# A change to a kernel

A Trainium2 kernel in Tile for eight cores. Each change is traced through the code before it is run; then its result is given, and at the end why.

## The inputs

From the reference program:

~~~python
kernel_name = 'mk_audio_tower_d1_tok_audfeat768_r4_4eade9'
~~~

The reference program's inputs, by name, type and shape, before any split over the cores:

~~~text
x: bfloat16 [128, 125, 192]
L0_tok_gamma: bfloat16 [192]
L0_tok_beta: bfloat16 [192]
L0_tok_w: bfloat16 [192]
L0_tok_b: bfloat16 [1]
L0_attn_w_qkv: bfloat16 [192, 2304]
L0_attn_w_out: bfloat16 [768, 192]
L0_attn_b_out: bfloat16 [192]
L0_ffn_shared_gate: bfloat16 [192, 384]
L0_ffn_shared_up: bfloat16 [192, 384]
L0_ffn_shared_down: bfloat16 [384, 192]
L0_ffn_routed_gate: bfloat16 [3, 192, 384]
L0_ffn_routed_up: bfloat16 [3, 192, 384]
L0_ffn_routed_down: bfloat16 [3, 384, 192]
L0_ffn_router_w: bfloat16 [192, 3]
L0_ffn_routing_bias: bfloat16 [3]
~~~

## The kernel

This version passes the check below.

~~~python
import numpy as np
import ml_dtypes
from contextlib import ExitStack
import concourse.bass as bass
import concourse.tile as tile
from concourse import mybir
BF = mybir.dt.bfloat16
F32 = mybir.dt.float32
I32 = mybir.dt.int32
ACT = mybir.ActivationFunctionType
ALU = mybir.AluOpType
AX = mybir.AxisListType
ET = mybir.EngineType
NB, NT, KP, D = 16, 125, 87, 192
H, DH, E, I = 12, 64, 3, 384
HP = H // 2
INNER = H * DH
GB = 4
NG = NB // GB
GT = GB * KP
CH = 116
NCH = GT // CH
EPS = 1e-5
BIG = 1e26
TAB = "exp_and_others"
TAB0 = "natural_log_exp_and_others"
def input_shard_spec():
    return {"x": (("core_a", "core_b", "hbm"), None, None)}
def kernel(tc, ins, outs):
    nc = tc.nc
    out = outs[0]
    x = ins["x"]
    ident_np = np.eye(128, dtype=np.float32).astype(ml_dtypes.bfloat16)
    iota_np = np.broadcast_to(np.arange(KP, dtype=np.float32), (128, KP)).astype(ml_dtypes.bfloat16)
    cb_np = np.concatenate([ident_np, iota_np], axis=1)
    tri_np = np.where(np.arange(NT)[None, :] < np.arange(128)[:, None], -1e-30, 0.0).astype(np.float32)
    cb_d = nc.inline_tensor(np.ascontiguousarray(cb_np), name="cbf")
    tri_d = nc.inline_tensor(tri_np, name="ctri")
    with ExitStack() as es:
        cp = es.enter_context(tc.sbuf_pool(name="const", bufs=1))
        wk = es.enter_context(tc.sbuf_pool(name="work", bufs=2))
        pp = es.enter_context(tc.psum_pool(name="ps", bufs=8))
        es.enter_context(tc.manual_schedule(engines={ET.PE, ET.Activation, ET.DVE, ET.Pool}))
        TT = nc.vector.tensor_tensor
        STT = nc.vector.scalar_tensor_tensor
        TS = nc.vector.tensor_scalar
        MM = nc.tensor.matmul
        def ps(dtype=F32):
            return pp.tile([128, 512 if dtype == F32 else 1024], dtype, name="bank", tag="bank")
        dma = nc.sync.dma_start
        cb = cp.tile([128, 128 + KP], BF, name="cb")
        tri = cp.tile([128, NT], F32, name="tri")
        x_sb = cp.tile([128, NB, D], BF, name="x_sb")
        gb = cp.tile([128, 3, D], BF, name="gb")
        b0 = cp.tile([128, 1], BF, name="b0")
        xv = x[:, :, :].rearrange("b n d -> n b d")
        def load_x(g):
            dma(out=x_sb[:NT, g * GB:(g + 1) * GB, :], in_=xv[:, g * GB:(g + 1) * GB, :])
        load_x(0)
        dma(out=gb[:, 0, :], in_=ins["L0_tok_gamma"][:].partition_broadcast(128))
        dma(out=gb[:, 1, :], in_=ins["L0_tok_w"][:].partition_broadcast(128))
        dma(out=cb[:, :], in_=cb_d[:, :])
        dma(out=tri[:, :], in_=tri_d[:, :])
        dma(out=gb[:, 2, :], in_=ins["L0_tok_beta"][:].partition_broadcast(128))
        dma(out=b0[:, :], in_=ins["L0_tok_b"][:].partition_broadcast(128))
        wqkv = cp.tile([128, 2, 3 * INNER], BF, name="wqkv")
        dma(out=wqkv[:, 0, :], in_=ins["L0_attn_w_qkv"][0:128, :])
        dma(out=wqkv[64:128, 1, :], in_=ins["L0_attn_w_qkv"][128:192, :])
        load_x(1)
        load_x(2)
        load_x(3)
        ident = cb[:, 0:128]
        iota = cb[:, 128:128 + KP]
        dma(out=x_sb[NT:NT + 1, :, :], in_=ins["L0_attn_b_out"][:].partition_broadcast(NB).unsqueeze(0))
        wo = cp.tile([128, HP, D], BF, name="wo")
        dma(out=wo[:, :, :], in_=ins["L0_attn_w_out"][:, :].rearrange("(a p) d -> p a d", p=128))
        rw = cp.tile([128, 3, E], BF, name="rw")
        rwd = ins["L0_ffn_router_w"]
        dma(out=rw[:, 0, :], in_=rwd[0:128, :])
        dma(out=rw[0:64, 1, :], in_=rwd[128:192, :])
        dma(out=rw[64:128, 1, :], in_=rwd[0:64, :])
        dma(out=rw[:, 2, :], in_=rwd[64:192, :])
        rb = cp.tile([128, E], BF, name="rb")
        dma(out=rb[:, :], in_=ins["L0_ffn_routing_bias"][:].partition_broadcast(128))
        wgu = cp.tile([128, 2, 2, 4, I], BF, name="wgu")
        for j, nm in enumerate(("gate", "up")):
            s = ins["L0_ffn_shared_" + nm]
            r = ins["L0_ffn_routed_" + nm]
            dma(out=wgu[:, 0, j, 0, :], in_=s[0:128, :])
            dma(out=wgu[0:64, 1, j, 0, :], in_=s[128:192, :])
            dma(out=wgu[:, 0, j, 1:4, :], in_=r[:, 0:128, :].rearrange("e k i -> k e i"))
            dma(out=wgu[0:64, 1, j, 1:4, :], in_=r[:, 128:192, :].rearrange("e k i -> k e i"))
        wd = cp.tile([128, 4, 3, D], BF, name="wd")
        dma(out=wd[:, 0, :, :], in_=ins["L0_ffn_shared_down"][:, :].rearrange("(a p) d -> p a d", p=128))
        dma(out=wd[:, 1:4, :, :].rearrange("p e a d -> p (e a) d"),
            in_=ins["L0_ffn_routed_down"][:, :, :].rearrange("e (a p) d -> p (e a) d", p=128))
        ones = cp.tile([128, 1], BF, name="ones")
        P = cp.tile([128, NB, 2 * CH + KP], BF, name="P")
        V1 = [cp.tile([128, GB, H, DH + 1], BF, name=f"V{i}") for i in range(2)]
        zz = cp.tile([128, NB, 2, H], F32, name="zz")
        fl = cp.tile([128, 1], F32, name="fl")
        epst = cp.tile([128, 1], F32, name="epst")
        nc.gpsimd.memset(epst[:, :], EPS)
        mhalf = cp.tile([128, GB], F32, name="mhalf")
        nmr = cp.tile([128, GB], F32, name="nmr")
        nc.gpsimd.memset(mhalf[:, :], -0.5)
        nc.gpsimd.memset(P[96:128, 0:GB, CH:CH + KP], 1.0)
        nc.vector.memset(wqkv[0:64, 1, :], 0.0)
        nc.vector.memset(V1[0][:, :, :, DH:], 1.0)
        nc.vector.memset(P[:, :, 0:CH], 0.0)
        nc.gpsimd.memset(P[96:128, GB:2 * GB, CH:CH + KP], 1.0)
        nc.gpsimd.memset(V1[1][:, :, :, DH:], 1.0)
        nc.gpsimd.memset(ones[:, :], 1.0)
        nc.gpsimd.memset(fl[:, :], 0.0)
        nc.gpsimd.memset(P[:, 0:GB, CH + KP:], 0.0)
        nc.gpsimd.memset(P[96:128, 2 * GB:, CH:CH + KP], 1.0)
        def fills():
            nc.gpsimd.memset(P[:, GB:, CH + KP:], 0.0)
            nc.gpsimd.memset(wgu[64:128, 1, :, :, :].bitcast(F32), 0.0)
            nc.gpsimd.tensor_scalar(out=wd[:].rearrange("p e a d -> p (e a d)"),
                                    in0=wd[:].rearrange("p e a d -> p (e a d)"), scalar1=0.5, scalar2=None, op0=ALU.mult)
        nc.scalar.preload_act_table_set(TAB0)
        gw = cp.tile([128, D], F32, name="gw")
        junk = cp.tile([128, 2, D], F32, name="junk")
        gsum = cp.tile([128, 1], F32, name="gsum")
        bsum = cp.tile([128, 1], F32, name="bsum")
        csum = cp.tile([128, 1], F32, name="csum")
        xn = cp.tile([128, NB, D], BF, name="xn")
        rank = cp.tile([128, NB], F32, name="rank")
        sc = cp.tile([128, NB], F32, name="sc")
        rstd = cp.tile([128, NB], F32, name="rstd")
        mv = cp.tile([128, NB, 2], F32, name="mv")
        G = [dict() for _ in range(NG)]
        def rsqrt(o, var, tmp):
            nc.gpsimd.tensor_scalar(out=tmp, in0=var, scalar1=EPS, scalar2=None, op0=ALU.add)
            nc.gpsimd.tensor_tensor(out=o, in0=tmp, in1=mhalf[:o.shape[0], 0:o.shape[1]], op=ALU.pow)
        ticks = [0]
        due = {}
        def defer(d, f):
            due.setdefault(ticks[0] + d, []).append(f)
        def run(fs):
            for f in fs:
                ticks[0] += 1
                for q in due.pop(ticks[0], []):
                    q()
                f()
        def flush():
            while due:
                ticks[0] += 1
                for q in due.pop(ticks[0], []):
                    q()
        def sel_a(g):
            bs = range(g * GB, (g + 1) * GB)
            gs = slice(g * GB, (g + 1) * GB)
            n = NT
            dot = wk.tile([128, GB], F32, name="dot")
            st = wk.tile([128, GB, 6], F32, name="st")
            t = wk.tile([128, 6, GB], F32, name="tsm")
            s3 = wk.tile([128, 3, GB], BF, name="s3")
            G[g]["s3"] = s3
            mean, var = mv[:n, gs, 0], mv[:n, gs, 1]
            for i, b in enumerate(bs):
                nc.vector.bn_stats(out=st[:n, i, :], in_=x_sb[:n, b, :])
                if i > 0:
                    nc.vector.bn_aggr(out=mv[:n, b - 1, :], in_=st[:n, i - 1, :])
            if g == 0:
                STT(out=gw[:], in0=gb[:, 0, :], scalar=1.0, in1=gb[:, 1, :], op0=ALU.mult, op1=ALU.mult, accum_out=gsum[:])
            nc.vector.bn_aggr(out=mv[:n, bs[-1], :], in_=st[:n, GB - 1, :])
            if g == 0:
                nc.scalar.activation(out=t[:n, 5], in_=var, func=ACT.Ln, bias=epst[:n, 0:1])
                nc.scalar.activation(out=t[:n, 0], in_=t[:n, 5], func=ACT.Exp, scale=-0.5)
                nc.scalar.preload_act_table_set(TAB)
            else:
                TS(out=t[:n, 5], in0=var, scalar1=EPS, scalar2=None, op0=ALU.add)
                ib = wk.tile([128, GB], I32, name="ib")
                TS(out=ib[:n], in0=t[:n, 5].bitcast(I32), scalar1=1, scalar2=None, op0=ALU.arith_shift_right)
                TS(out=t[:n, 0].bitcast(I32), in0=ib[:n], scalar1=-1, scalar2=0x5f375a86, op0=ALU.mult, op1=ALU.add)
                for _ in range(2):
                    TT(out=t[:n, 1], in0=t[:n, 0], in1=t[:n, 0], op=ALU.mult)
                    STT(out=t[:n, 2], in0=t[:n, 1], scalar=-0.5, in1=t[:n, 5], op0=ALU.mult, op1=ALU.mult)
                    STT(out=t[:n, 0], in0=t[:n, 2], scalar=1.5, in1=t[:n, 0], op0=ALU.add, op1=ALU.mult)
            for i, b in enumerate(bs):
                STT(out=junk[:n, i % 2], in0=x_sb[:n, b, :], scalar=1.0, in1=gw[:n], op0=ALU.mult, op1=ALU.mult,
                    accum_out=dot[:n, i:i + 1])
                if g == 0 and i == 0:
                    TS(out=gsum[:], in0=gsum[:], scalar1=-1.0, scalar2=None, op0=ALU.mult)
            def rest():
                TT(out=t[:n, 1], in0=t[:n, 0], in1=t[:n, 0], op=ALU.mult)
                STT(out=t[:n, 2], in0=var, scalar=EPS, in1=t[:n, 1], op0=ALU.add, op1=ALU.mult)
                TS(out=t[:n, 2], in0=t[:n, 2], scalar1=-0.5, scalar2=1.5, op0=ALU.mult, op1=ALU.add)
                TT(out=rstd[:n, gs], in0=t[:n, 0], in1=t[:n, 2], op=ALU.mult)
                STT(out=t[:n, 3], in0=mean, scalar=gsum[:n, 0:1], in1=dot[:n, :], op0=ALU.mult, op1=ALU.add)
                if g == 0:
                    STT(out=nmr[:n], in0=mean, scalar=-1.0, in1=rstd[:n, gs], op0=ALU.mult, op1=ALU.mult)
                    STT(out=junk[:, 0], in0=gb[:, 2, :], scalar=1.0, in1=gb[:, 1, :], op0=ALU.mult, op1=ALU.mult,
                        accum_out=bsum[:])
                    TT(out=csum[:], in0=bsum[:], in1=b0[:], op=ALU.add)
                TT(out=t[:n, 4], in0=t[:n, 3], in1=rstd[:n, gs], op=ALU.mult)
                TS(out=sc[:n, gs], in0=t[:n, 4], scalar1=csum[:n, 0:1], scalar2=None, op0=ALU.add)
                nc.vector.tensor_copy(out=s3[:n, 0], in_=sc[:n, gs])
                TT(out=t[:n, 5], in0=sc[:n, gs], in1=s3[:n, 0], op=ALU.subtract)
                nc.vector.tensor_copy(out=s3[:n, 1], in_=t[:n, 5])
                TT(out=s3[:n, 2], in0=t[:n, 5], in1=s3[:n, 1], op=ALU.subtract)
                for i, b in enumerate(bs):
                    if g == 0:
                        nc.scalar.activation(out=xn[:n, b, :], in_=x_sb[:n, b, :], func=ACT.Identity,
                                             scale=rstd[:n, b:b + 1], bias=nmr[:n, i:i + 1])
                    else:
                        nc.gpsimd.tensor_scalar(out=xn[:n, b, :], in0=x_sb[:n, b, :], scalar1=mv[:n, b, 0:1],
                                                scalar2=rstd[:n, b:b + 1], op0=ALU.subtract, op1=ALU.mult)
            rest()
        def sel_b(g):
            bs = range(g * GB, (g + 1) * GB)
            n = NT
            s3 = G[g]["s3"]
            srow = ps()
            for i, b in enumerate(bs):
                for k in range(3):
                    MM(srow[:n, i * n:(i + 1) * n], lhsT=s3[:n, k, i:i + 1].to_broadcast([n, n]),
                       rhs=ident[:n, :n], start=(k == 0), stop=(k == 2))
            jk = wk.tile([128, NT], BF, name="jk")
            for i, b in enumerate(bs):
                STT(out=jk[:n], in0=srow[:n, i * n:(i + 1) * n], scalar=sc[:n, b:b + 1], in1=tri[:n],
                    op0=ALU.subtract, op1=ALU.is_gt, accum_out=rank[:n, b:b + 1])
                TS(out=P[:n, b, CH:CH + KP], in0=iota[:n], scalar1=rank[:n, b:b + 1], scalar2=None, op0=ALU.is_equal)
        def sel_c(g):
            n = NT
            G[g]["xnT"] = xnT = wk.tile([128, 2, GT], BF, name="xnT")
            for k in range(2):
                gx = ps()
                for i in range(GB):
                    b = g * GB + i
                    MM(gx[:, i * KP:(i + 1) * KP], lhsT=xn[:n, b, k * 64:k * 64 + 128], rhs=P[:n, b, CH:CH + KP],
                       start=True, stop=True)
                if k == 0 or g > 0:
                    nc.scalar.copy(out=xnT[:, k, :], in_=gx[:, 0:GT])
                else:
                    nc.vector.tensor_copy(out=xnT[:, k, :], in_=gx[:, 0:GT])
        def alloc_qkv(g):
            G[g]["qT"] = wk.tile([128, HP, GT], BF, name="qT")
            G[g]["kT"] = wk.tile([128, HP, GT], BF, name="kT")
            G[g]["oT"] = wk.tile([128, HP, GT], BF, name="oT")
        def qk_unit(g, p):
            xnT = G[g]["xnT"]
            for j in range(2):
                t = ps()
                e0 = j * INNER + p * 128
                for k in range(2):
                    MM(t[:, 0:GT], lhsT=wqkv[:, k, e0:e0 + 128], rhs=xnT[:, k, :], start=(k == 0), stop=(k == 1))
                if j == 0:
                    nc.scalar.copy(out=G[g]["qT"][:, p, :], in_=t[:, 0:GT])
                else:
                    (nc.scalar.copy if p % 2 else nc.vector.tensor_copy)(out=G[g]["kT"][:, p, :], in_=t[:, 0:GT])
        def v_unit(g, b):
            xnT = G[g]["xnT"]
            bs = slice(b * KP, (b + 1) * KP)
            for j in range(2):
                t = ps()
                e0 = 2 * INNER + j * 384
                for k in range(2):
                    MM(t[:KP, 0:384], lhsT=xnT[:, k, bs], rhs=wqkv[:, k, e0:e0 + 384], start=(k == 0), stop=(k == 1))
                nc.scalar.copy(out=V1[g % 2][:KP, b, j * 6:(j + 1) * 6, 0:DH],
                               in_=t[:KP, 0:384].rearrange("p (h d) -> p h d", h=6))
        def qkv_units(g):
            alloc_qkv(g)
            return [lambda p=p: qk_unit(g, p) for p in range(HP)] + [lambda b=b: v_unit(g, b) for b in range(GB)]
        def at_r(g, u, mx=False):
            qT, kT = G[g]["qT"], G[g]["kT"]
            b, hf = divmod(u, 2)
            bs = slice(b * KP, (b + 1) * KP)
            w = 3 * KP
            def scores(T, a, bb, start):
                for j in range(3):
                    for par in range(2):
                        r = slice(par * 64, par * 64 + 64)
                        MM(T[par][:KP, j * KP:(j + 1) * KP], lhsT=a[r, hf * 3 + j, bs], rhs=bb[r, hf * 3 + j, bs],
                           start=start, stop=True, skip_group_check=not start)
            if mx:
                S = [ps(), ps()]
                scores(S, qT, kT, True)
                nm = wk.tile([128, 2, 3], BF, name="nm", bufs=1)
                for par in range(2):
                    nc.vector.tensor_reduce(out=nm[:KP, par], in_=S[par][:KP, 0:w].rearrange("p (j m) -> p j m", j=3),
                                            axis=AX.X, op=ALU.max, negate=True)
            T = [ps(), ps()]
            if mx:
                for par in range(2):
                    for j in range(3):
                        MM(T[par][:KP, j * KP:(j + 1) * KP], lhsT=nm[:KP, par, j:j + 1].to_broadcast([KP, KP]),
                           rhs=ident[:KP, :KP], start=(j == 0), stop=False, skip_group_check=True)
            scores(T, kT, qT, not mx)
            at = wk.tile([128, 2, w], BF, name="at", bufs=4)
            for par in range(2):
                nc.scalar.activation(out=at[:KP, par, :], in_=T[par][:KP, 0:w], func=ACT.Exp, scale=DH ** -0.5)
            G[g]["at", u] = at
        def at_c(g, u):
            at = G[g]["at", u]
            b, hf = divmod(u, 2)
            O = ps()
            for j in range(3):
                for par in range(2):
                    i = 2 * j + par
                    MM(O[:KP, i * (DH + 1):(i + 1) * (DH + 1)], lhsT=at[:KP, par, j * KP:(j + 1) * KP],
                       rhs=V1[g % 2][:KP, b, hf * 6 + i, :], start=True, stop=True)
            if hf == 0:
                G[g]["o", b] = wk.tile([128, H, DH], BF, name="o", bufs=3)
            Ov = O[:KP, 0:6 * (DH + 1)].rearrange("p (h d) -> p h d", h=6)
            hs = slice(hf * 6, hf * 6 + 6)
            z = zz[:KP, g * GB + b, :, hs]
            nc.vector.tensor_copy(out=z[:, 0], in_=Ov[:, :, DH])
            nc.vector.reciprocal(out=z[:, 1], in_=z[:, 0])
            TT(out=G[g]["o", b][:KP, hs, :], in0=Ov[:, :, 0:DH], in1=z[:, 1].unsqueeze(2).to_broadcast([KP, 6, DH]), op=ALU.mult)
        def at_x(g, b):
            o = G[g]["o", b]
            tp = ps(BF)
            for p in range(HP):
                nc.tensor.transpose(tp[:, p * 88:p * 88 + KP], in_=o[:KP, 2 * p:2 * p + 2, :].rearrange("p h d -> p (h d)"),
                                    identity=ident[:KP, :KP])
            nc.scalar.copy(out=G[g]["oT"][:, :, b * KP:(b + 1) * KP], in_=tp[:, 0:HP * 88].rearrange("p (a n) -> p a n", a=HP)[:, :, 0:KP])
        def alloc_ffn(g):
            G[g]["h"] = wk.tile([128, NCH, D], F32, name="h")
            G[g]["hn"] = wk.tile([128, NCH, 2 * D], BF, name="hn", bufs=1)
            G[g]["hnT"] = wk.tile([128, 3, GT], BF, name="hnT")
            G[g]["lp"] = None
        def wout(g, c):
            n = CH
            hp = ps()
            hs = hp[:n, 0:D]
            t0 = g * GT + c * CH
            bl = list(range(t0 // KP, (t0 + CH - 1) // KP + 1))
            for i, b in enumerate(bl):
                o = CH + t0 - b * KP
                MM(hs, lhsT=P[:NT + 1, b, o:o + CH], rhs=x_sb[:NT + 1, b, :], start=(i == 0), stop=False)
            for p in range(HP):
                MM(hs, lhsT=G[g]["oT"][:, p, c * CH:(c + 1) * CH], rhs=wo[:, p, :], start=False, stop=(p == HP - 1))
            st = wk.tile([128, 6], F32, name="st2")
            nc.vector.bn_stats(out=st[:n, :], in_=hs)
            nc.scalar.copy(out=G[g]["h"][:n, c, :], in_=hs)
            m2 = wk.tile([128, 4], F32, name="m2", bufs=3)
            nc.vector.bn_aggr(out=m2[:n, 0:2], in_=st[:n, :])
            rsqrt(m2[:n, 2:3], m2[:n, 1:2], m2[:n, 3:4])
            G[g]["m2", c] = m2
        def ln_a(g, c):
            n = CH
            h, m2 = G[g]["h"], G[g]["m2", c]
            hf = wk.tile([128, D], F32, name="hf", bufs=3)
            TS(out=hf[:n, :], in0=h[:n, c, :], scalar1=m2[:n, 0:1], scalar2=m2[:n, 2:3], op0=ALU.subtract, op1=ALU.mult)
            G[g]["hf", c] = hf
        def ln_b(g, c):
            n = CH
            hn, hf = G[g]["hn"], G[g]["hf", c]
            nc.scalar.copy(out=hn[:n, c, 0:D], in_=hf[:n])
            nc.gpsimd.tensor_tensor(out=hn[:n, c, D:], in0=hf[:n], in1=hn[:n, c, 0:D], op=ALU.subtract)
        def tr(g, c):
            n = CH
            hn, hnT = G[g]["hn"], G[g]["hnT"]
            tp = ps(BF)
            for k in range(3):
                nc.tensor.transpose(tp[:, k * CH:(k + 1) * CH], in_=hn[:n, c, k * 128:(k + 1) * 128], identity=ident[:n, :n])
            nc.scalar.copy(out=hnT[:, :, c * CH:(c + 1) * CH], in_=tp[:, 0:3 * CH].rearrange("p (k n) -> p k n", k=3))
        def router(g):
            n = CH
            hnT = G[g]["hnT"]
            lp = ps()
            for c in range(NCH):
                for k in range(3):
                    MM(lp[:n, c * E:(c + 1) * E], lhsT=hnT[:, k, c * CH:(c + 1) * CH], rhs=rw[:, k, :],
                       start=(k == 0), stop=(k == 2))
            r = wk.tile([128, 4, NCH, E], F32, name="r")
            m = wk.tile([128, 2, NCH, 1], F32, name="m")
            TT(out=r[:n, 0], in0=lp[:n, 0:NCH * E].rearrange("p (c e) -> p c e", c=NCH),
               in1=rb[:n].unsqueeze(1).to_broadcast([n, NCH, E]), op=ALU.add)
            nc.scalar.activation(out=r[:n, 1], in_=r[:n, 0], func=ACT.Exp, scale=-1.0)
            G[g]["cw"] = cw = wk.tile([128, NCH, E], F32, name="cw")
            def rest():
                TS(out=r[:n, 1], in0=r[:n, 1], scalar1=1.0, scalar2=None, op0=ALU.add)
                nc.vector.reciprocal(out=r[:n, 0], in_=r[:n, 1])
                nc.vector.tensor_reduce(out=m[:n, 0], in_=r[:n, 0], axis=AX.X, op=ALU.min)
                TT(out=r[:n, 1], in0=r[:n, 0], in1=m[:n, 0].to_broadcast([n, NCH, E]), op=ALU.not_equal)
                TT(out=m[:n, 1], in0=r[:n, 1, :, 1:2], in1=r[:n, 1, :, 2:3], op=ALU.mult)
                kp = r[:n, 2]
                TS(out=kp[:, :, 0:1], in0=m[:n, 1], scalar1=-1.0, scalar2=1.0, op0=ALU.mult, op1=ALU.add)
                STT(out=kp[:, :, 1:2], in0=m[:n, 1], scalar=1.0, in1=r[:n, 1, :, 2:3], op0=ALU.add, op1=ALU.subtract)
                nc.vector.tensor_copy(out=kp[:, :, 2:3], in_=r[:n, 1, :, 2:3])
                TT(out=r[:n, 1], in0=kp, in1=r[:n, 0], op=ALU.mult)
                nc.vector.tensor_reduce(out=m[:n, 0], in_=r[:n, 1], axis=AX.X, op=ALU.add)
                nc.vector.reciprocal(out=m[:n, 1], in_=m[:n, 0])
                TT(out=cw[:n], in0=r[:n, 1], in1=m[:n, 1].to_broadcast([n, NCH, E]), op=ALU.mult)
            defer(1, rest)
        def gu_units(g):
            G[g]["hT"] = hT = wk.tile([128, 4, 3, GT], BF, name="hT")
            hnT = G[g]["hnT"]
            def unit(e, it):
                q = []
                for j in range(2):
                    q.append(ps())
                    for k in range(2):
                        MM(q[j][:, 0:GT], lhsT=wgu[:, k, j, e, it * 128:(it + 1) * 128], rhs=hnT[:, k, :],
                           start=(k == 0), stop=(k == 1))
                th = wk.tile([128, GT], F32, name="th", bufs=3)
                sg = wk.tile([128, GT], BF, name="sg", bufs=3)
                nc.scalar.activation(out=th[:], in_=q[0][:, 0:GT], func=ACT.Tanh, scale=0.5)
                pool = (e * 3 + it) % 3 > 0
                if pool:
                    us = wk.tile([128, GT], BF, name="us", bufs=3)
                    nc.scalar.copy(out=us[:], in_=q[1][:, 0:GT])
                def rest():
                    STT(out=sg[:], in0=th[:], scalar=1.0, in1=q[0][:, 0:GT], op0=ALU.add, op1=ALU.mult)
                    if pool:
                        TT(out=hT[:, e, it, :], in0=us[:], in1=sg[:], op=ALU.mult)
                    else:
                        TT(out=hT[:, e, it, :], in0=q[1][:, 0:GT], in1=sg[:], op=ALU.mult)
                defer(1, rest)
            return [lambda e=e, it=it: unit(e, it) for e in range(4) for it in range(3)]
        def dn_units(g, last=False):
            hT, h, cw = G[g]["hT"], G[g]["h"], G[g]["cw"]
            n = CH
            y = wk.tile([128, NCH, D + 2], BF, name="y")
            def unit(c):
                dn = [ps(), ps()]
                for e in range(4):
                    for it in range(3):
                        MM(dn[e // 2][:n, (e % 2) * D:(e % 2 + 1) * D], lhsT=hT[:, e, it, c * CH:(c + 1) * CH],
                           rhs=wd[:, e, it, :], start=(it == 0), stop=(it == 2))
                a = wk.tile([128, D], F32, name="a")
                TT(out=a[:n], in0=dn[0][:n, 0:D], in1=h[:n, c, :], op=ALU.add)
                for e in range(1, 4):
                    STT(out=(y[:n, c, 0:D] if e == 3 else a[:n]), in0=dn[e // 2][:n, (e % 2) * D:(e % 2 + 1) * D],
                        scalar=cw[:n, c, e - 1:e], in1=a[:n], op0=ALU.mult, op1=ALU.add)
            us = [lambda c=c: unit(c) for c in range(NCH)]
            if last:
                return send3(g, y, us)
            return us + [lambda: send(g, y)]
        def flag(y):
            am = wk.tile([128, 1], F32, name="am", bufs=1)
            nc.vector.tensor_reduce(out=am[:KP], in_=zz[:KP].rearrange("p b a h -> p (b a h)"), axis=AX.X, op=ALU.max)
            TS(out=fl[:KP], in0=am[:KP], scalar1=BIG, scalar2=0.0, op0=ALU.is_lt, op1=ALU.is_equal)
            nc.vector.tensor_copy(out=y[:CH, 0, D:], in_=fl[:CH].to_broadcast([CH, 2]))
        ov = out[:, :, :].rearrange("b k d -> (b k) d").rearrange("(r g c p) d -> g c p r d", r=8, g=NG, c=NCH)
        def send(g, y):
            ev = [wk.tile([128, 8, D + 2], BF, name=f"ev{c}") for c in range(NCH)]
            es2 = ExitStack()
            cc = es2.enter_context(tc.collective(replica_groups=[list(range(8))],
                                                 shared_outs=[e[:CH, :, 0:D] for e in ev], sems=1))
            (recv,) = cc.sems
            inc = 0
            for c in range(NCH):
                inc += cc.remote_dma_broadcast_einops(ev[c][:CH, :, 0:D], y[:CH, c, 0:D], remote_sem=recv,
                                                      repeat="R p f -> S p R f")
            def rest():
                cc.wait_inc(recv, inc, acquire=[e[:CH, :, 0:D] for e in ev])
                es2.close()
                for c in range(NCH):
                    dma(out=ov[g, c], in_=ev[c][:CH, :, 0:D])
            defer(5, rest)
        def send3(g, y, us):
            ev = G[g]["ev"] = [wk.tile([128, 8, D + 2], BF, name=f"ev{c}") for c in range(NCH)]
            es2 = ExitStack()
            w = [D + 2, D, D]
            cc = []
            def first():
                flag(y)
                cc.append(es2.enter_context(tc.collective(replica_groups=[list(range(8))],
                                                          shared_outs=[ev[c][:CH, :, 0:w[c]] for c in range(NCH)], sems=NCH)))
            def one(c):
                us[c]()
                cc[0].remote_dma_broadcast_einops(ev[c][:CH, :, 0:w[c]], y[:CH, c, 0:w[c]], remote_sem=cc[0].sems[c],
                                                  repeat="R p f -> S p R f")
            def last():
                for c in range(NCH):
                    cc[0].wait_inc(cc[0].sems[c], 16, acquire=[ev[c][:CH, :, 0:w[c]]])
                    dma(out=ov[g, c], in_=ev[c][:CH, :, 0:D])
                es2.close()
            return [first] + [lambda c=c: one(c) for c in range(NCH)] + [last]
        def tail_steps(g, mx=False):
            alloc_ffn(g)
            R = lambda u: at_r(g, u, mx)
            C = lambda u: at_c(g, u)
            X = lambda b: at_x(g, b)
            W = lambda c: wout(g, c)
            A = lambda c: ln_a(g, c)
            B = lambda c: ln_b(g, c)
            Tr = lambda c: tr(g, c)
            seq = [
                (R, 0, R, 1), (C, 0, R, 2), (C, 1, R, 3), (C, 2, R, 4), (X, 0, C, 3, R, 5), (C, 4, R, 6),
                (X, 1, C, 5, R, 7), (W, 0, C, 6), (X, 2, C, 7), (A, 0, W, 1), (B, 0, X, 3), (A, 1),
                (B, 1, Tr, 0, W, 2), (), (Tr, 1, A, 2), (B, 2), (), (Tr, 2), (lambda _: router(g), 0)]
            def step(st):
                for i in range(0, len(st), 2):
                    st[i](st[i + 1])
            return [lambda st=st: step(st) for st in seq]
        def merge(a, b):
            na, nb = len(a), len(b)
            j = 0
            r = []
            for i, f in enumerate(a):
                r.append(f)
                while j < nb and (j + 1) * na <= (i + 1) * nb:
                    r.append(b[j])
                    j += 1
            return r + b[j:]
        sel_a(0)
        sel_b(0)
        sel_c(0)
        q0 = qkv_units(0)
        run([lambda: sel_a(1)] + q0[:7] + [lambda: (sel_b(1), fills())] + q0[7:] + [lambda: sel_c(1)])
        for g in range(NG):
            pre = [lambda: sel_a(g + 2)] if g + 2 < NG else []
            mid = [lambda: sel_b(g + 2)] if g + 2 < NG else []
            post = [lambda: sel_c(g + 2)] if g + 2 < NG else []
            gu = gu_units(g - 1) if g > 0 else []
            dn = dn_units(g - 1) if g > 0 else []
            qk = qkv_units(g + 1) if g + 1 < NG else [lambda: None] * 4
            fill = gu[:3] + pre + gu[3:] + qk[:3] + dn + mid + qk[3:] + post
            run(merge(tail_steps(g), fill))
        run(gu_units(NG - 1) + [lambda: None])
        run(dn_units(NG - 1, True))
        flush()
        bp = ps()
        MM(bp[:1, 0:8], lhsT=ones[:CH, 0:1], rhs=G[NG - 1]["ev"][0][:CH, :, D:D + 1].rearrange("p r o -> p (r o)"),
           start=True, stop=True)
        bad = cp.tile([1, 1], mybir.dt.int32, name="bad")
        nbf = cp.tile([1, 1], F32, name="nbf")
        nc.vector.tensor_reduce(out=nbf[:], in_=bp[:1, 0:8], axis=AX.X, op=ALU.add)
        nc.vector.tensor_copy(out=bad[:], in_=nbf[:])
        nbad = nc.values_load(bad[:1, :1], min_val=0, max_val=8 * 128)
        with tc.If(nbad > 0):
            for g in range(NG):
                sel_c(g)
                for stage in (qkv_units, lambda g: tail_steps(g, True), gu_units, dn_units):
                    run(stage(g))
                    flush()
~~~

## The check

Each version is built for the chip and then run in the instruction-level simulator with its race detector on. The run must end, and the outputs must be finite and agree with the reference within bounds. A version can fail by a data race, a semaphore race, a deadlock, NaN or inf, wrong values, a read of memory that it has not written, or a refusal by the build. The simulator fills memory that was never written with NaN and refuses most reads of bytes that still belong to an earlier tile. Tile gives a tile its slot at its first write; tiles of one tag take their slots in the order in which the code first writes them, while other ready work may be reordered; a deadlock over slots is found when the kernel is built. The race detector takes semaphore waits and drains, with what follows from them, as order. Queue order serves between TensorE's matmuls and transposes, except in the row-tile case below; on another engine it does not order a compute instruction's write after an earlier compute instruction's read, whatever the distance. It also counts as data races, when nothing orders them, two engines on one PSUM bank and 32-partition quadrant, reads included; two matmuls from different row tiles of one tiling mode into one bank and quadrant; and two Pool instructions in which different Q7 cores both read or both write the same 16 partitions, the cores being counted from each operand's start partition. A wait on an engine's compute instruction covers its earlier compute instructions. Most reads of SBUF or PSUM bytes last written under another tensor's name are refused, padding included.

## Change 1, to the kernel above

~~~diff
--- before.py
+++ after.py
@@ -63,10 +63,10 @@
         dma(out=tri[:, :], in_=tri_d[:, :])
         dma(out=gb[:, 2, :], in_=ins["L0_tok_beta"][:].partition_broadcast(128))
         dma(out=b0[:, :], in_=ins["L0_tok_b"][:].partition_broadcast(128))
+        load_x(1)
         wqkv = cp.tile([128, 2, 3 * INNER], BF, name="wqkv")
         dma(out=wqkv[:, 0, :], in_=ins["L0_attn_w_qkv"][0:128, :])
         dma(out=wqkv[64:128, 1, :], in_=ins["L0_attn_w_qkv"][128:192, :])
-        load_x(1)
         load_x(2)
         load_x(3)
         ident = cb[:, 0:128]
@@ -97,12 +97,13 @@
         ones = cp.tile([128, 1], BF, name="ones")
         P = cp.tile([128, NB, 2 * CH + KP], BF, name="P")
         V1 = [cp.tile([128, GB, H, DH + 1], BF, name=f"V{i}") for i in range(2)]
-        zz = cp.tile([128, NB, 2, H], F32, name="zz")
+        zz = cp.tile([128, NB, H], F32, name="zz")
+        am = cp.tile([128, 4], F32, name="am")
         fl = cp.tile([128, 1], F32, name="fl")
         epst = cp.tile([128, 1], F32, name="epst")
         nc.gpsimd.memset(epst[:, :], EPS)
         mhalf = cp.tile([128, GB], F32, name="mhalf")
-        nmr = cp.tile([128, GB], F32, name="nmr")
+        nmr = cp.tile([128, NB], F32, name="nmr")
         nc.gpsimd.memset(mhalf[:, :], -0.5)
         nc.gpsimd.memset(P[96:128, 0:GB, CH:CH + KP], 1.0)
         nc.vector.memset(wqkv[0:64, 1, :], 0.0)
@@ -117,8 +118,6 @@
         def fills():
             nc.gpsimd.memset(P[:, GB:, CH + KP:], 0.0)
             nc.gpsimd.memset(wgu[64:128, 1, :, :, :].bitcast(F32), 0.0)
-            nc.gpsimd.tensor_scalar(out=wd[:].rearrange("p e a d -> p (e a d)"),
-                                    in0=wd[:].rearrange("p e a d -> p (e a d)"), scalar1=0.5, scalar2=None, op0=ALU.mult)
         nc.scalar.preload_act_table_set(TAB0)
         gw = cp.tile([128, D], F32, name="gw")
         junk = cp.tile([128, 2, D], F32, name="junk")
@@ -144,71 +143,113 @@
                 for q in due.pop(ticks[0], []):
                     q()
                 f()
+        def chain(fs, first=1, per=1):
+            for i, f in enumerate(fs):
+                defer(first + i // per, f)
         def flush():
             while due:
                 ticks[0] += 1
                 for q in due.pop(ticks[0], []):
                     q()
-        def sel_a(g):
+        def sel_a(g, per=1):
             bs = range(g * GB, (g + 1) * GB)
             gs = slice(g * GB, (g + 1) * GB)
             n = NT
             dot = wk.tile([128, GB], F32, name="dot")
             st = wk.tile([128, GB, 6], F32, name="st")
             t = wk.tile([128, 6, GB], F32, name="tsm")
+            ib = wk.tile([128, GB], I32, name="ib")
             s3 = wk.tile([128, 3, GB], BF, name="s3")
             G[g]["s3"] = s3
             mean, var = mv[:n, gs, 0], mv[:n, gs, 1]
-            for i, b in enumerate(bs):
-                nc.vector.bn_stats(out=st[:n, i, :], in_=x_sb[:n, b, :])
-                if i > 0:
-                    nc.vector.bn_aggr(out=mv[:n, b - 1, :], in_=st[:n, i - 1, :])
-            if g == 0:
-                STT(out=gw[:], in0=gb[:, 0, :], scalar=1.0, in1=gb[:, 1, :], op0=ALU.mult, op1=ALU.mult, accum_out=gsum[:])
-            nc.vector.bn_aggr(out=mv[:n, bs[-1], :], in_=st[:n, GB - 1, :])
-            if g == 0:
-                nc.scalar.activation(out=t[:n, 5], in_=var, func=ACT.Ln, bias=epst[:n, 0:1])
-                nc.scalar.activation(out=t[:n, 0], in_=t[:n, 5], func=ACT.Exp, scale=-0.5)
-                nc.scalar.preload_act_table_set(TAB)
-            else:
-                TS(out=t[:n, 5], in0=var, scalar1=EPS, scalar2=None, op0=ALU.add)
-                ib = wk.tile([128, GB], I32, name="ib")
-                TS(out=ib[:n], in0=t[:n, 5].bitcast(I32), scalar1=1, scalar2=None, op0=ALU.arith_shift_right)
-                TS(out=t[:n, 0].bitcast(I32), in0=ib[:n], scalar1=-1, scalar2=0x5f375a86, op0=ALU.mult, op1=ALU.add)
-                for _ in range(2):
-                    TT(out=t[:n, 1], in0=t[:n, 0], in1=t[:n, 0], op=ALU.mult)
-                    STT(out=t[:n, 2], in0=t[:n, 1], scalar=-0.5, in1=t[:n, 5], op0=ALU.mult, op1=ALU.mult)
-                    STT(out=t[:n, 0], in0=t[:n, 2], scalar=1.5, in1=t[:n, 0], op0=ALU.add, op1=ALU.mult)
-            for i, b in enumerate(bs):
-                STT(out=junk[:n, i % 2], in0=x_sb[:n, b, :], scalar=1.0, in1=gw[:n], op0=ALU.mult, op1=ALU.mult,
+            y, y2, a, u, r, v = (t[:n, i] for i in range(6))
+            def bn(i):
+                nc.vector.bn_stats(out=st[:n, i, :], in_=x_sb[:n, bs[i], :])
+            def ag(i):
+                nc.vector.bn_aggr(out=mv[:n, bs[i], :], in_=st[:n, i, :])
+            def dt(i):
+                STT(out=junk[:n, i % 2], in0=x_sb[:n, bs[i], :], scalar=1.0, in1=gw[:n], op0=ALU.mult, op1=ALU.mult,
                     accum_out=dot[:n, i:i + 1])
-                if g == 0 and i == 0:
-                    TS(out=gsum[:], in0=gsum[:], scalar1=-1.0, scalar2=None, op0=ALU.mult)
-            def rest():
-                TT(out=t[:n, 1], in0=t[:n, 0], in1=t[:n, 0], op=ALU.mult)
-                STT(out=t[:n, 2], in0=var, scalar=EPS, in1=t[:n, 1], op0=ALU.add, op1=ALU.mult)
-                TS(out=t[:n, 2], in0=t[:n, 2], scalar1=-0.5, scalar2=1.5, op0=ALU.mult, op1=ALU.add)
-                TT(out=rstd[:n, gs], in0=t[:n, 0], in1=t[:n, 2], op=ALU.mult)
-                STT(out=t[:n, 3], in0=mean, scalar=gsum[:n, 0:1], in1=dot[:n, :], op0=ALU.mult, op1=ALU.add)
-                if g == 0:
-                    STT(out=nmr[:n], in0=mean, scalar=-1.0, in1=rstd[:n, gs], op0=ALU.mult, op1=ALU.mult)
-                    STT(out=junk[:, 0], in0=gb[:, 2, :], scalar=1.0, in1=gb[:, 1, :], op0=ALU.mult, op1=ALU.mult,
-                        accum_out=bsum[:])
-                    TT(out=csum[:], in0=bsum[:], in1=b0[:], op=ALU.add)
-                TT(out=t[:n, 4], in0=t[:n, 3], in1=rstd[:n, gs], op=ALU.mult)
-                TS(out=sc[:n, gs], in0=t[:n, 4], scalar1=csum[:n, 0:1], scalar2=None, op0=ALU.add)
-                nc.vector.tensor_copy(out=s3[:n, 0], in_=sc[:n, gs])
-                TT(out=t[:n, 5], in0=sc[:n, gs], in1=s3[:n, 0], op=ALU.subtract)
-                nc.vector.tensor_copy(out=s3[:n, 1], in_=t[:n, 5])
-                TT(out=s3[:n, 2], in0=t[:n, 5], in1=s3[:n, 1], op=ALU.subtract)
-                for i, b in enumerate(bs):
+            def acts():
+                nc.scalar.activation(out=v, in_=var, func=ACT.Ln, bias=epst[:n, 0:1])
+                nc.scalar.activation(out=y, in_=v, func=ACT.Exp, scale=-0.5)
+            def sq():
+                TT(out=y2, in0=y, in1=y, op=ALU.mult)
+            def vy():
+                STT(out=a, in0=var, scalar=EPS, in1=y2, op0=ALU.add, op1=ALU.mult)
+            def wf():
+                TS(out=a, in0=a, scalar1=-0.5, scalar2=1.5, op0=ALU.mult, op1=ALU.add)
+            def yw():
+                TT(out=y, in0=y, in1=a, op=ALU.mult)
+            def shift():
+                TS(out=ib[:n], in0=v.bitcast(I32), scalar1=1, scalar2=None, op0=ALU.arith_shift_right)
+            def magic():
+                TS(out=y.bitcast(I32), in0=ib[:n], scalar1=-1, scalar2=0x5f375a86, op0=ALU.mult, op1=ALU.add)
+            def ve():
+                TS(out=v, in0=var, scalar1=EPS, scalar2=None, op0=ALU.add)
+            def cen():
+                STT(out=u, in0=mean, scalar=gsum[:n, 0:1], in1=dot[:n, :], op0=ALU.mult, op1=ALU.add)
+            def uy():
+                TT(out=u, in0=u, in1=y, op=ALU.mult)
+            def fin():
+                TT(out=r, in0=u, in1=a, op=ALU.mult)
+            def rs():
+                TT(out=rstd[:n, gs], in0=y, in1=a, op=ALU.mult)
+            def nm():
+                STT(out=nmr[:n, gs], in0=mean, scalar=-1.0, in1=rstd[:n, gs], op0=ALU.mult, op1=ALU.mult)
+            def sc1():
+                TS(out=s3[:n, 0], in0=r, scalar1=csum[:n, 0:1], scalar2=None, op0=ALU.add)
+                TS(out=sc[:n, gs], in0=r, scalar1=csum[:n, 0:1], scalar2=None, op0=ALU.add)
+            def sc2():
+                TT(out=s3[:n, 1], in0=sc[:n, gs], in1=s3[:n, 0], op=ALU.subtract)
+                TT(out=v, in0=sc[:n, gs], in1=s3[:n, 0], op=ALU.subtract)
+            def sc3():
+                TT(out=s3[:n, 2], in0=v, in1=s3[:n, 1], op=ALU.subtract)
+            def norm():
+                for b in bs:
                     if g == 0:
                         nc.scalar.activation(out=xn[:n, b, :], in_=x_sb[:n, b, :], func=ACT.Identity,
-                                             scale=rstd[:n, b:b + 1], bias=nmr[:n, i:i + 1])
+                                             scale=rstd[:n, b:b + 1], bias=nmr[:n, b:b + 1])
                     else:
-                        nc.gpsimd.tensor_scalar(out=xn[:n, b, :], in0=x_sb[:n, b, :], scalar1=mv[:n, b, 0:1],
-                                                scalar2=rstd[:n, b:b + 1], op0=ALU.subtract, op1=ALU.mult)
-            rest()
+                        nc.gpsimd.tensor_scalar(out=xn[:n, b, :], in0=x_sb[:n, b, :], scalar1=rstd[:n, b:b + 1],
+                                                scalar2=nmr[:n, b:b + 1], op0=ALU.mult, op1=ALU.add)
+            if g == 0:
+                for i in range(GB):
+                    bn(i)
+                    if i > 0:
+                        ag(i - 1)
+                STT(out=gw[:], in0=gb[:, 0, :], scalar=1.0, in1=gb[:, 1, :], op0=ALU.mult, op1=ALU.mult, accum_out=gsum[:])
+                ag(GB - 1)
+                acts()
+                STT(out=junk[:, 0], in0=gb[:, 2, :], scalar=1.0, in1=gb[:, 1, :], op0=ALU.mult, op1=ALU.mult,
+                    accum_out=bsum[:])
+                TS(out=gsum[:], in0=gsum[:], scalar1=-1.0, scalar2=None, op0=ALU.mult)
+                dt(0)
+                TT(out=csum[:], in0=bsum[:], in1=b0[:], op=ALU.add)
+                dt(1)
+                sq()
+                dt(2)
+                vy()
+                dt(3)
+                wf()
+                cen()
+                rs()
+                uy()
+                nm()
+                fin()
+                norm()
+                sc1()
+                sc2()
+                sc3()
+                return
+            fs = [lambda: bn(0), lambda: bn(1), lambda: (ag(0), bn(2)), lambda: (ag(1), bn(3)), lambda: (ag(2), dt(0)),
+                  lambda: (ag(3), dt(1))]
+            if g == 1:
+                fs += [lambda: (acts(), nc.scalar.preload_act_table_set(TAB), dt(2)), lambda: dt(3)]
+            else:
+                fs += [lambda: (ve(), dt(2)), shift, lambda: (dt(3), magic()), sq, vy, wf, yw, cen, sq, vy, wf, yw]
+            fs += [lambda: (sq(), cen()), vy, lambda: (wf(), uy()), lambda: (rs(), fin()), nm, lambda: (sc1(), norm()), sc2, sc3]
+            chain(fs, per=per)
         def sel_b(g):
             bs = range(g * GB, (g + 1) * GB)
             n = NT
@@ -218,11 +259,17 @@
                 for k in range(3):
                     MM(srow[:n, i * n:(i + 1) * n], lhsT=s3[:n, k, i:i + 1].to_broadcast([n, n]),
                        rhs=ident[:n, :n], start=(k == 0), stop=(k == 2))
-            jk = wk.tile([128, NT], BF, name="jk")
+            jk = wk.tile([128, 2, NT], BF, name="jk")
+            def rk(b, i):
+                STT(out=jk[:n, i % 2], in0=srow[:n, i * n:(i + 1) * n], scalar=sc[:n, b:b + 1], in1=tri[:n],
+                    op0=ALU.subtract, op1=ALU.is_gt, accum_out=rank[:n, b:b + 1])
+            def oh(b):
+                TS(out=P[:n, b, CH:CH + KP], in0=iota[:n], scalar1=rank[:n, b:b + 1], scalar2=None, op0=ALU.is_equal)
             for i, b in enumerate(bs):
-                STT(out=jk[:n], in0=srow[:n, i * n:(i + 1) * n], scalar=sc[:n, b:b + 1], in1=tri[:n],
-                    op0=ALU.subtract, op1=ALU.is_gt, accum_out=rank[:n, b:b + 1])
-                TS(out=P[:n, b, CH:CH + KP], in0=iota[:n], scalar1=rank[:n, b:b + 1], scalar2=None, op0=ALU.is_equal)
+                rk(b, i)
+                if i > 0:
+                    oh(b - 1)
+            oh(bs[-1])
         def sel_c(g):
             n = NT
             G[g]["xnT"] = xnT = wk.tile([128, 2, GT], BF, name="xnT")
@@ -306,10 +353,10 @@
                 G[g]["o", b] = wk.tile([128, H, DH], BF, name="o", bufs=3)
             Ov = O[:KP, 0:6 * (DH + 1)].rearrange("p (h d) -> p h d", h=6)
             hs = slice(hf * 6, hf * 6 + 6)
-            z = zz[:KP, g * GB + b, :, hs]
-            nc.vector.tensor_copy(out=z[:, 0], in_=Ov[:, :, DH])
-            nc.vector.reciprocal(out=z[:, 1], in_=z[:, 0])
-            TT(out=G[g]["o", b][:KP, hs, :], in0=Ov[:, :, 0:DH], in1=z[:, 1].unsqueeze(2).to_broadcast([KP, 6, DH]), op=ALU.mult)
+            z = zz[:KP, g * GB + b, hs]
+            nc.vector.reciprocal(out=z, in_=Ov[:, :, DH])
+            ob = G[g]["o", b]
+            defer(1, lambda: TT(out=ob[:KP, hs, :], in0=Ov[:, :, 0:DH], in1=z.unsqueeze(2).to_broadcast([KP, 6, DH]), op=ALU.mult))
         def at_x(g, b):
             o = G[g]["o", b]
             tp = ps(BF)
@@ -337,9 +384,11 @@
             nc.vector.bn_stats(out=st[:n, :], in_=hs)
             nc.scalar.copy(out=G[g]["h"][:n, c, :], in_=hs)
             m2 = wk.tile([128, 4], F32, name="m2", bufs=3)
-            nc.vector.bn_aggr(out=m2[:n, 0:2], in_=st[:n, :])
-            rsqrt(m2[:n, 2:3], m2[:n, 1:2], m2[:n, 3:4])
+            def stat():
+                nc.vector.bn_aggr(out=m2[:n, 0:2], in_=st[:n, :])
+                rsqrt(m2[:n, 2:3], m2[:n, 1:2], m2[:n, 3:4])
             G[g]["m2", c] = m2
+            chain([stat, lambda: None, lambda: None, lambda: ln_a(g, c), lambda: ln_b(g, c)])
         def ln_a(g, c):
             n = CH
             h, m2 = G[g]["h"], G[g]["m2", c]
@@ -372,21 +421,21 @@
                in1=rb[:n].unsqueeze(1).to_broadcast([n, NCH, E]), op=ALU.add)
             nc.scalar.activation(out=r[:n, 1], in_=r[:n, 0], func=ACT.Exp, scale=-1.0)
             G[g]["cw"] = cw = wk.tile([128, NCH, E], F32, name="cw")
-            def rest():
-                TS(out=r[:n, 1], in0=r[:n, 1], scalar1=1.0, scalar2=None, op0=ALU.add)
-                nc.vector.reciprocal(out=r[:n, 0], in_=r[:n, 1])
-                nc.vector.tensor_reduce(out=m[:n, 0], in_=r[:n, 0], axis=AX.X, op=ALU.min)
-                TT(out=r[:n, 1], in0=r[:n, 0], in1=m[:n, 0].to_broadcast([n, NCH, E]), op=ALU.not_equal)
-                TT(out=m[:n, 1], in0=r[:n, 1, :, 1:2], in1=r[:n, 1, :, 2:3], op=ALU.mult)
-                kp = r[:n, 2]
-                TS(out=kp[:, :, 0:1], in0=m[:n, 1], scalar1=-1.0, scalar2=1.0, op0=ALU.mult, op1=ALU.add)
-                STT(out=kp[:, :, 1:2], in0=m[:n, 1], scalar=1.0, in1=r[:n, 1, :, 2:3], op0=ALU.add, op1=ALU.subtract)
-                nc.vector.tensor_copy(out=kp[:, :, 2:3], in_=r[:n, 1, :, 2:3])
-                TT(out=r[:n, 1], in0=kp, in1=r[:n, 0], op=ALU.mult)
-                nc.vector.tensor_reduce(out=m[:n, 0], in_=r[:n, 1], axis=AX.X, op=ALU.add)
-                nc.vector.reciprocal(out=m[:n, 1], in_=m[:n, 0])
-                TT(out=cw[:n], in0=r[:n, 1], in1=m[:n, 1].to_broadcast([n, NCH, E]), op=ALU.mult)
-            defer(1, rest)
+            kp = r[:n, 2]
+            chain([
+                lambda: TS(out=r[:n, 1], in0=r[:n, 1], scalar1=1.0, scalar2=None, op0=ALU.add),
+                lambda: nc.vector.reciprocal(out=r[:n, 0], in_=r[:n, 1]),
+                lambda: nc.vector.tensor_reduce(out=m[:n, 0], in_=r[:n, 0], axis=AX.X, op=ALU.min),
+                lambda: TT(out=r[:n, 1], in0=r[:n, 0], in1=m[:n, 0].to_broadcast([n, NCH, E]), op=ALU.not_equal),
+                lambda: TT(out=m[:n, 1], in0=r[:n, 1, :, 1:2], in1=r[:n, 1, :, 2:3], op=ALU.mult),
+                lambda: (TS(out=kp[:, :, 0:1], in0=m[:n, 1], scalar1=-1.0, scalar2=1.0, op0=ALU.mult, op1=ALU.add),
+                         STT(out=kp[:, :, 1:2], in0=m[:n, 1], scalar=1.0, in1=r[:n, 1, :, 2:3], op0=ALU.add, op1=ALU.subtract),
+                         nc.vector.tensor_copy(out=kp[:, :, 2:3], in_=r[:n, 1, :, 2:3])),
+                lambda: TT(out=r[:n, 1], in0=kp, in1=r[:n, 0], op=ALU.mult),
+                lambda: nc.vector.tensor_reduce(out=m[:n, 0], in_=r[:n, 1], axis=AX.X, op=ALU.add),
+                lambda: nc.vector.reciprocal(out=m[:n, 1], in_=m[:n, 0]),
+                lambda: TS(out=r[:n, 3], in0=r[:n, 1], scalar1=0.5, scalar2=None, op0=ALU.mult),
+                lambda: TT(out=cw[:n], in0=r[:n, 3], in1=m[:n, 1].to_broadcast([n, NCH, E]), op=ALU.mult)])
         def gu_units(g):
             G[g]["hT"] = hT = wk.tile([128, 4, 3, GT], BF, name="hT")
             hnT = G[g]["hnT"]
@@ -404,13 +453,13 @@
                 if pool:
                     us = wk.tile([128, GT], BF, name="us", bufs=3)
                     nc.scalar.copy(out=us[:], in_=q[1][:, 0:GT])
-                def rest():
-                    STT(out=sg[:], in0=th[:], scalar=1.0, in1=q[0][:, 0:GT], op0=ALU.add, op1=ALU.mult)
+                def fin():
                     if pool:
                         TT(out=hT[:, e, it, :], in0=us[:], in1=sg[:], op=ALU.mult)
                     else:
                         TT(out=hT[:, e, it, :], in0=q[1][:, 0:GT], in1=sg[:], op=ALU.mult)
-                defer(1, rest)
+                defer(1, lambda: STT(out=sg[:], in0=th[:], scalar=1.0, in1=q[0][:, 0:GT], op0=ALU.add, op1=ALU.mult))
+                defer(2, fin)
             return [lambda e=e, it=it: unit(e, it) for e in range(4) for it in range(3)]
         def dn_units(g, last=False):
             hT, h, cw = G[g]["hT"], G[g]["h"], G[g]["cw"]
@@ -422,19 +471,30 @@
                     for it in range(3):
                         MM(dn[e // 2][:n, (e % 2) * D:(e % 2 + 1) * D], lhsT=hT[:, e, it, c * CH:(c + 1) * CH],
                            rhs=wd[:, e, it, :], start=(it == 0), stop=(it == 2))
-                a = wk.tile([128, D], F32, name="a")
-                TT(out=a[:n], in0=dn[0][:n, 0:D], in1=h[:n, c, :], op=ALU.add)
-                for e in range(1, 4):
+                a = wk.tile([128, D], F32, name="a", bufs=4)
+                def acc(e):
                     STT(out=(y[:n, c, 0:D] if e == 3 else a[:n]), in0=dn[e // 2][:n, (e % 2) * D:(e % 2 + 1) * D],
-                        scalar=cw[:n, c, e - 1:e], in1=a[:n], op0=ALU.mult, op1=ALU.add)
+                        scalar=(cw[:n, c, e - 1:e] if e else 0.5), in1=(a[:n] if e else h[:n, c, :]),
+                        op0=ALU.mult, op1=ALU.add)
+                acc(0)
+                if last:
+                    for e in range(1, 4):
+                        acc(e)
+                else:
+                    for e in range(1, 4):
+                        defer(e, lambda e=e: acc(e))
             us = [lambda c=c: unit(c) for c in range(NCH)]
             if last:
                 return send3(g, y, us)
-            return us + [lambda: send(g, y)]
+            return us + [lambda: defer(4, lambda: send(g, y))]
         def flag(y):
-            am = wk.tile([128, 1], F32, name="am", bufs=1)
-            nc.vector.tensor_reduce(out=am[:KP], in_=zz[:KP].rearrange("p b a h -> p (b a h)"), axis=AX.X, op=ALU.max)
-            TS(out=fl[:KP], in0=am[:KP], scalar1=BIG, scalar2=0.0, op0=ALU.is_lt, op1=ALU.is_equal)
+            zf = zz[:KP].rearrange("p b h -> p (b h)")
+            nc.vector.tensor_reduce(out=am[:KP, 0:1], in_=zf, axis=AX.X, op=ALU.max)
+            nc.vector.tensor_reduce(out=am[:KP, 1:2], in_=zf, axis=AX.X, op=ALU.min)
+            TS(out=am[:KP, 2:3], in0=am[:KP, 0:1], scalar1=BIG, scalar2=None, op0=ALU.is_lt)
+            TS(out=am[:KP, 3:4], in0=am[:KP, 1:2], scalar1=1.0 / BIG, scalar2=None, op0=ALU.is_gt)
+            TT(out=am[:KP, 2:3], in0=am[:KP, 2:3], in1=am[:KP, 3:4], op=ALU.mult)
+            TS(out=fl[:KP], in0=am[:KP, 2:3], scalar1=-1.0, scalar2=1.0, op0=ALU.mult, op1=ALU.add)
             nc.vector.tensor_copy(out=y[:CH, 0, D:], in_=fl[:CH].to_broadcast([CH, 2]))
         ov = out[:, :, :].rearrange("b k d -> (b k) d").rearrange("(r g c p) d -> g c p r d", r=8, g=NG, c=NCH)
         def send(g, y):
@@ -478,13 +538,11 @@
             C = lambda u: at_c(g, u)
             X = lambda b: at_x(g, b)
             W = lambda c: wout(g, c)
-            A = lambda c: ln_a(g, c)
-            B = lambda c: ln_b(g, c)
             Tr = lambda c: tr(g, c)
             seq = [
                 (R, 0, R, 1), (C, 0, R, 2), (C, 1, R, 3), (C, 2, R, 4), (X, 0, C, 3, R, 5), (C, 4, R, 6),
-                (X, 1, C, 5, R, 7), (W, 0, C, 6), (X, 2, C, 7), (A, 0, W, 1), (B, 0, X, 3), (A, 1),
-                (B, 1, Tr, 0, W, 2), (), (Tr, 1, A, 2), (B, 2), (), (Tr, 2), (lambda _: router(g), 0)]
+                (X, 1, C, 5, R, 7), (W, 0, C, 6), (X, 2, C, 7), (W, 1), (X, 3), (Tr, 0), (W, 2), (Tr, 1), (), (), (),
+                (Tr, 2), (lambda _: router(g), 0)]
             def step(st):
                 for i in range(0, len(st), 2):
                     st[i](st[i + 1])
@@ -503,17 +561,17 @@
         sel_b(0)
         sel_c(0)
         q0 = qkv_units(0)
-        run([lambda: sel_a(1)] + q0[:7] + [lambda: (sel_b(1), fills())] + q0[7:] + [lambda: sel_c(1)])
+        run([lambda: sel_a(1, 2)] + q0[:7] + [lambda: None, lambda: sel_b(1)] + q0[7:] + [lambda: sel_c(1), fills])
         for g in range(NG):
-            pre = [lambda: sel_a(g + 2)] if g + 2 < NG else []
+            pre = [lambda: sel_a(g + 2, 2 if g == 0 else 1)] if g + 2 < NG else []
             mid = [lambda: sel_b(g + 2)] if g + 2 < NG else []
             post = [lambda: sel_c(g + 2)] if g + 2 < NG else []
             gu = gu_units(g - 1) if g > 0 else []
             dn = dn_units(g - 1) if g > 0 else []
             qk = qkv_units(g + 1) if g + 1 < NG else [lambda: None] * 4
-            fill = gu[:3] + pre + gu[3:] + qk[:3] + dn + mid + qk[3:] + post
+            fill = pre + gu + qk[:3] + dn + qk[3:8] + mid + qk[8:] + post
             run(merge(tail_steps(g), fill))
-        run(gu_units(NG - 1) + [lambda: None])
+        run(gu_units(NG - 1) + [lambda: None] * 2)
         run(dn_units(NG - 1, True))
         flush()
         bp = ps()
@@ -527,6 +585,6 @@
         with tc.If(nbad > 0):
             for g in range(NG):
                 sel_c(g)
-                for stage in (qkv_units, lambda g: tail_steps(g, True), gu_units, dn_units):
+                for stage in (qkv_units, lambda g: merge(tail_steps(g, True), [lambda: None] * 40), gu_units, dn_units):
                     run(stage(g))
                     flush()
~~~

### Trace

1. Hunks in order.
 - `load_x(1)` moves ahead of the `wqkv` loads.
 - `zz` becomes [128, 16, 12]. `am` becomes a const tile [128, 4]. `nmr` grows to 16 columns.
 - `fills` loses the in-place halving of `wd`.
 - `chain` is new. `sel_a` is split into small closures, and `ib` is now declared for every group.
 - `sel_b`: `jk` gets two halves, and `oh` trails `rk` by one block.
 - `at_c`: reciprocal straight from PSUM, with the multiply deferred one tick.
 - `wout`: `stat`, `ln_a` and `ln_b` are deferred by 1, 4 and 5 ticks.
 - `router` becomes an 11-link chain using `r[:, 3]`.
 - `gu_units` defers its two steps by 1 and 2 ticks. `dn_units` defers `acc` by 1 to 3, with `a` at 4 bufs. `send` is deferred by 4.
 - `flag` uses max and min. `seq`, the first `run`, `fill`, the trailing `None`s and the fallback branch change.

2. `run` drains `due` for a tick, then calls `f`. A deferred read or write therefore sits, in program order, at the start of a later tick. For each chain the question is whether a consumer is emitted before its producer.

3. `sel_a(0)` has no deferral. `acts` gives v = ln(var+eps) and y = exp(-v/2). Then y2 = y², a = (var+eps)·y2, a = 1.5-0.5a. `gsum` is negated before `cen`, `csum` is written before `sc1`, and `nm` comes before `norm`. `junk[:, 0]` is rewritten by `dt(0)` after the bsum STT, but nothing reads `junk`. Closed.

4. `sel_a(1, 2)`: the list has 6+2+8 = 16 entries, and at two per tick they fall due on ticks 2 to 9. `q0[:7]` takes ticks 2 to 8, `None` takes 9 and `sel_b(1)` takes 10, so `sc3` precedes the read of `s3`. `sel_c(1)` is tick 14, after `norm` at tick 9. Is Ln still in the active table? `preload_act_table_set(TAB)` is now emitted after group 1's `acts`. Only Identity and copies come between, and by the Trainium skill's page on ScalarE such cheap functions are in every set. The first Tanh is in the loop. Closed.

5. `sel_a(2, 2)`: 6+12+8 = 26 entries, 13 ticks. In loop 0 `fill` has 13 items against 19 steps. `pre` follows step 1 at tick 3, so the chain ends at tick 16. `mid`, index 9, follows step 14 at tick 25. `sel_a(3)` runs one entry per tick: `pre` at tick 2, chain end at tick 28. In loop 1 `mid` is index 25 of 29, after step 17, at tick 44. Both hold. In the chain, `magic` follows `shift`. Two full sq/vy/wf/yw rounds and a final one keep the former three Newton steps. `cen` comes twice with the same operands, and `uy` follows the second.

6. Arithmetic: r = (u·y)·a replaces u·(y·a), a rounding-level change in the ranking score. `s3[0]` and `sc` are computed from the same r and `csum`, and `s3[1]` and `v` from the same difference, so the three-way split still rebuilds `sc`. A near-tie against the reference could flip only at ulp scale.

7. `wout`: does `tr` come after `ln_b` at +5? W0 is step 7 and Tr0 is step 11, four steps apart, so at least one fill is needed. In loop 0 the fills emitted after steps 7 to 10 number floor(143/19) - floor(91/19) = 7-4 = 3, so Tr0 is at +7. For W1 (step 9) and Tr1 (step 13) the count is 8-6 = 2, giving +6. W2 to Tr2 is steps 12 to 17, already +5 without fills, and `due` runs first. Later loops have 29, 26 and 20 fills, which is denser. The fallback branch merges 40 `None`s for this reason. Closed by `merge`.

8. `at_c` and `at_x`: the multiply lands one tick after C. C1 is step 2 with X0 at step 4; C3 is 4 with X1 at 6; C5 is 6 with X2 at 8; C7 is 8 with X3 at 10. W0 needs blocks 0 and 1, W1 needs 1 and 2, W2 needs 2 and 3, and each transpose precedes its use. `z` and `ob` are bound per call. The new reciprocal and the multiply each have a single PSUM tensor input, which is legal.

9. Could the eight banks deadlock? It is enough that a bank's deferred reader is emitted before eight more banks are claimed.
 - `O` is followed by two banks in its step (four in the `mx` form) before its multiply.
 - A `gu` q[1] is read at +2, with one tick of at most four banks between.
 - `dn[1]` is read through +3. In loop 1 the order is dn0, dn1, W2, dn2, so three banks follow dn0 before its last read, and three follow dn1.
 - In loop 3 the dn units are separated by an empty step, Tr2 and then `router`.
 All are below eight.

10. SBUF slots: `th` is read at +1; `us` and `sg` end at +2, with three bufs, and `fin` of T is emitted before unit T+2. `a` has three live tiles in four slots. `st2` lives one tick. Growth is near 1.5 KiB for `a` and 0.5 KiB for `jk`, with `zz` giving back 0.75 KiB; the large tiles total roughly 175 KiB, under the 208 KiB usable.

11. Router: the chain needs 11 ticks and ends in `cw`. In loops 1 to 3 `dn` comes far later. At the end, step 18 is tick R, two fills follow, `gu` runs from R+3 to R+14, and `None`s are R+15 and R+16. `cw` is at R+11, and the last `fin` is at R+16, before `dn`. `r[3]` is written before it is read. The half removed from `wd` returns as 0.5 in `acc(0)` and in `r[3]`, covering shared and routed experts alike.

12. `send`: it is called four ticks after its step, while the last `acc(3)` is at most three ticks after its unit. Group 2's send falls inside the last `gu` run, and its `wait_inc` comes five ticks later, before `send3`. Semaphore use is unchanged. In `send3` the `acc`s are immediate.

13. `flag` reads `zz[:KP]`, filled for 16 blocks and 12 heads by all `at_c` calls. `fl` beyond KP is memset. Ordinary sums keep reciprocals between 1e-26 and 1e26, so the branch is not taken. An infinite sum gives 0 and a zero sum gives inf; both flag.

14. `fills` now runs after `sel_c(1)`. The right padding of `P` for groups 1 to 3 is read first by `wout(1)`, and the `wgu` padding by `gu_units(0)`; both are in loop 1. The Pool `norm` starts at partition 0 for every operand, with `nmr` and `rstd` both fp32. `nm` writes `nmr` before `norm`.

15. The riskiest new access is the deferred `ln_b` write of `hn` before `tr`; the fills placed by `merge` close it with Tr0 at +7 in the thinnest loop. No fault was found. The remaining doubt is a ranking near-tie or a builder detail out of view. The forecast is a pass.

Verdict before the run: it passes the check (chance of passing: 82 in 100).

### Result

The version passed the check.

## Why change 1 passed

A near version deadlocked:

~~~text
concourse.bass_interp.DeadlockException: Deadlock detected!
Tile a_3669 (needed by I-3670, InstTensorScalarPtr from kernel.py::476) is waiting for a slot of tag 'a' (without tag= or offset=, a tile's tag is its name) of pool 'work' (bufs=2); all of that tag's slots are held by a_3634, a_3651.
If the tiles on a line above must be live at the same time, raise bufs= for their tag or give some of them another tag.
Core 0, ins I-3671, InstTensorScalarPtr from kernel.py::476 deadlocked waiting for instruction I-3670, InstTensorScalarPtr from kernel.py::476 to start in instruction I-3671
[cut]
~~~

From that version to this one:

~~~diff
--- before.py
+++ after.py
@@ -472,5 +472,5 @@
                         MM(dn[e // 2][:n, (e % 2) * D:(e % 2 + 1) * D], lhsT=hT[:, e, it, c * CH:(c + 1) * CH],
                            rhs=wd[:, e, it, :], start=(it == 0), stop=(it == 2))
-                a = wk.tile([128, D], F32, name="a")
+                a = wk.tile([128, D], F32, name="a", bufs=4)
                 def acc(e):
                     STT(out=(y[:n, c, 0:D] if e == 3 else a[:n]), in0=dn[e // 2][:n, (e % 2) * D:(e % 2 + 1) * D],
@@ -487,5 +487,5 @@
             if last:
                 return send3(g, y, us)
-            return us + [lambda: send(g, y)]
+            return us + [lambda: defer(4, lambda: send(g, y))]
         def flag(y):
             zf = zz[:KP].rearrange("p b h -> p (b h)")
@@ -564,5 +564,5 @@
         run([lambda: sel_a(1, 2)] + q0[:7] + [lambda: None, lambda: sel_b(1)] + q0[7:] + [lambda: sel_c(1), fills])
         for g in range(NG):
-            pre = [lambda: sel_a(g + 2)] if g + 2 < NG else []
+            pre = [lambda: sel_a(g + 2, 2 if g == 0 else 1)] if g + 2 < NG else []
             mid = [lambda: sel_b(g + 2)] if g + 2 < NG else []
             post = [lambda: sel_c(g + 2)] if g + 2 < NG else []
@@ -586,5 +586,5 @@
             for g in range(NG):
                 sel_c(g)
-                for stage in (qkv_units, lambda g: tail_steps(g, True), gu_units, dn_units):
+                for stage in (qkv_units, lambda g: merge(tail_steps(g, True), [lambda: None] * 40), gu_units, dn_units):
                     run(stage(g))
                     flush()
~~~

The place most exposed is tag `a`. Except with `last`, the change stretches each `a` over four ticks: `acc(0)` writes it, and `defer(e, lambda e=e: acc(e))` puts its last reader, `acc(3)`, three ticks later.

In the main loops `merge` spaces the `dn` units. In loop 1 they fall at t, t+1 and t+3, and ticks run due work first, so two slots would do. The branch under `tc.If` runs `dn_units` bare, so the units fall at t, t+1 and t+2. The third unit's `acc(0)` is then emitted while two earlier `acc(3)` are still to come, and three tiles are live. `bufs=4` holds them.

The near version kept two slots. Its message fits: a_3669 waits on a_3634 and a_3651, and I-3671 waits for I-3670 to start. The gaps of 17 and 18 match consecutive units if tile names share the instruction counter: two bank tiles, 12 matmuls, one `acc(0)`, the `a` tile, plus one deferred `acc`, then two. So I-3670 is likely the third unit's `acc(0)` and I-3671 the first unit's `acc(3)`, behind it on the vector queue.

The deciding rule: same-tag tiles take slots in code order, a slot frees only after its tile's last use, and under `manual_schedule` DVE keeps the written order, so a write that needs a slot which only a later instruction on the same engine frees deadlocks the build.

On a chip. No chip run of this version is shown, and a pass in the simulator leaves that open.

The trace in hindsight. The forecast was right. Step 10 decided it with "`a` has three live tiles in four slots", the exact count the near version lacked. It gave no derivation: three are live only where `dn` units sit on consecutive ticks, which is the bare `dn_units` in the fallback branch. Steps 7 and 9 walked the merged loops, where two slots suffice.

Step 10 is false in "the large tiles total roughly 175 KiB": the printed large tiles sum to 166,712 bytes, about 163 KiB. The conclusion stands. Step 4 is false in "after `norm` at tick 9": `(sc1(), norm())` is entry 13 of the chain counted from 0, so at two per tick it falls due at tick 8, and only `sc2` and `sc3` fall at tick 9. The order before `sel_c(1)` at tick 14 holds all the same.

Step 13's "Ordinary sums keep reciprocals between 1e-26 and 1e26" is a guess about the data. The pass settles the ranking doubt of step 6 for these inputs only.

To carry over. When a tile's last reader is deferred by ticks, count the tiles of its tag live at once in every caller of that unit, including a fallback that runs the units back to back without the main loop's interleaving.
